# A change to a kernel

A Trainium2 kernel in raw Bass. Each change is traced through the code before it is run; then its result is given, and at the end why.

## The inputs

The reference program's inputs, by name, type and shape:

~~~text
x: float32 [128, 128, 2048]
itok_B_0_15: int32 [128]
itok_B_8_3872: int32 [128]
L0_cond_weights: float32 [16, 128, 128]
L1_cond_log_dt: float32 [128]
L1_cond_C: float32 [128, 64, 2]
L1_cond_log_A_real: float32 [128, 64]
L1_cond_A_imag: float32 [128, 64]
L1_cond_D: float32 [128]
~~~

## The kernel

This version passes the check below. Parts that the changes do not touch are left out, as marked.

~~~python
import concourse.bass as bass
from concourse import mybir
from contextlib import ExitStack
B, H, T = 128, 128, 2048
P = 128
N = 64
NCOND = 16
CHUNK = 256
NSEG = 2
SEG = T // NSEG
NCH = SEG // CHUNK
NBLK = SEG // P
BANK = 512
NQ = SEG // BANK
SLOTS = 4
GROUPS = H // SLOTS
AHEAD = 4
ROWS_FIRST = B + AHEAD
SETUP = 2, 4, 19, 20, 28, 29
ROW_GROUPS = (B - AHEAD) // SLOTS
PAD = 1024
PIECE = 256
COPIES = 16
KROW = P + CHUNK
ROUND = 12582912.0
LOG2E = 1.4426950408889634
LN2 = (0.693359375, -2.12194440e-4)
TWO_PI = (6.28125, 1.9350051879882812e-3, 3.019915981956752e-7)
INV_2PI = 0.15915494309189535
SIN_SCALE = 6.283185
EXP_POLY = [1 / 5040, 1 / 720, 1 / 120, 1 / 24, 1 / 6, 0.5, 1.0, 1.0]
HIGH, LOW = 17, 16
NEXP = HIGH + LOW
NTRIG = 2 * NEXP
COL_P1, COL_P2, COL_Q1, COL_Q2 = 0, HIGH, 2 * HIGH, 2 * HIGH + LOW
COL_M, COL_R, COL_DP = NTRIG, NTRIG + 2, NTRIG + 4
NCOL = NTRIG + 5
HS = 16
C_EYE, C_SWAP, C_ONES, C_TAU, C_OFF, C_EXP, C_DELTA = 0, 128, 256, 384, 384 + NTRIG, 384 + 2 * NTRIG, 384 + 2 * NTRIG + NEXP
NCONST = C_DELTA + CHUNK
def s4d_program(nc, x, cond, length, weights, log_dt, c_in, log_a_real, a_imag, d_in, const_in, out):
    fp32, fp32r, int32, uint8 = mybir.dt.float32, mybir.dt.float32r, mybir.dt.int32, mybir.dt.uint8
    ALU = mybir.AluOpType
    ACT = mybir.ActivationFunctionType
    x1_dram = [nc.dram_tensor(f"x1_scratch{i}", (B, H * SEG + PAD), fp32, kind="Internal").ap() for i in range(NSEG)]
    k_dram = nc.dram_tensor("k_scratch", (H, COPIES, 3 * KROW), fp32, kind="Internal").ap()
    b_dram = nc.dram_tensor("b_scratch", (H, P, 4 * P), fp32, kind="Internal").ap()
    edge_dram = nc.dram_tensor("edge_scratch", (H, P, B), fp32, kind="Internal").ap()
    ctx = ExitStack()
    with ctx:
        def sb(name, shape, dt=fp32):
            return ctx.enter_context(nc.sbuf_tensor(name, shape, dt))
        def sem(name):
            return ctx.enter_context(nc.semaphore(name))
        views = ExitStack()
        tile_r = [views.enter_context(nc.sbuf_tensor(f"tile_r{i}", [P, SEG], fp32r)) for i in range(SLOTS)]
# ... lines 57 to 60 left out
        row_x = [sb(f"row_x{i}", [P, SEG]) for i in range(SLOTS)]
# ... lines 62 to 99 left out
        def early(name, shape):
            return set_up.enter_context(nc.sbuf_tensor(name, shape, fp32))
# ... lines 102 to 116 left out
        x_hi = [sb(f"x_hi{i}", [P, SEG], fp32r) for i in range(2)]
        x_lo = [sb(f"x_lo{i}", [P, SEG], fp32r) for i in range(2)]
        w_hi = [sb(f"w_hi{i}", [P, P], fp32r) for i in range(2)]
        w_lo = [sb(f"w_lo{i}", [P, P], fp32r) for i in range(2)]
        bank = [ctx.enter_context(nc.psum_tensor(f"bank{i}", [P, BANK], fp32)) for i in range(8)]
# ... lines 122 to 132 left out
        row_halved = sem("row_halved")
        row_split = sem("row_split")
        row_made = sem("row_made")
# ... lines 136 to 170 left out
        u_ready = sem("u_ready")
        s_made = sem("s_made")
        s_ready = sem("s_ready")
        s_half = sem("s_half")
        s_split = sem("s_split")
        y_made = sem("y_made")
        y_seen = sem("y_seen")
        y_taken = sem("y_taken")
# ... lines 179 to 193 left out
        def row_groups(eng, group, *setup):
            group(0)
            for first, last, share in zip((1,) + SETUP, SETUP + (GROUPS,), setup + (None,)):
                with eng.Fori(first, last) as g:
                    group(g)
                if share:
                    share()
            for g in range(GROUPS, ROWS_FIRST // SLOTS):
                group(g)
        def channel_groups(eng, group):
            group(0, 0, True)
            with eng.Fori(1, ROW_GROUPS - 1) as g:
                group(g, 0, True)
            group(ROW_GROUPS - 1, 0, True)
            for g in range(ROW_GROUPS, GROUPS):
                group(g, 0, False)
            with eng.Fori(GROUPS, NSEG * GROUPS - 1) as g:
                group(g, 1, False)
            group(NSEG * GROUPS - 1, 1, False)
        def later(g, j, seg, d):
            k, gd = g * SLOTS + (j + d), g + (j + d) // SLOTS
            if isinstance(g, int):
                if k >= NSEG * H:
                    return None
                seg = k // H
            return seg, k, gd
        def states_before(seg, k):
            return k * NCH if seg == 0 else k * (NCH - 1) + H
        def splits_before(seg, k):
            return k * (NCH - 1) if seg == 0 else k * NCH - H
        def mats_before(seg, k):
            return k * 2 if seg == 0 else k + H
        def e_before(seg, k):
            return k * 3
        block = ctx.enter_context(nc.Block())
        NSETUP = 7
        @block.sync
        def _(sp):
# ... lines 232 to 239 left out
            sp.dma_start(d_bc[:, :], d_in.rearrange("(a h) -> a h", a=1).to_broadcast([P, H])).then_inc(consts_in, 16)
            def load_row(n, j, seg, b):
                if not (isinstance(n, int) and n < SLOTS):
                    sp.wait_ge(row_made, n * NQ - (SLOTS - 1) * NQ)
                sp.dma_start(row_x[j][:, :], x[bass.ds(b, 1), :, seg * SEG:(seg + 1) * SEG].rearrange("a c t -> (a c) t")).then_inc(x_loaded[j], 16)
            def rows(g, seg):
                for j in range(SLOTS):
                    n = g * SLOTS + j
                    load_row(n, j, seg, n if seg == 0 else n - B)
            def load_x1(seg, k, j, gd):
                if isinstance(k, int) and k % H == 0:
                    for i in range(SLOTS):
                        sp.wait_ge(x1_stored[i], 16 * (B // SLOTS) * (seg + 1))
                if not (isinstance(k, int) and k < SLOTS):
                    sp.wait_ge(x2_stored[j], gd * 16)
                sp.dma_start(tile[j], x1_dram[seg][:, bass.ds(k * SEG - seg * H * SEG, SEG)]).then_inc(x1_loaded[j], 16)
            def store_kernel(k, j):
                i = j % 2
                sp.wait_ge(k_ready, k + 1)
                sp.dma_start(k_dram[bass.ds(k, 1), :, :].rearrange("a s w -> (a s) w"), k_rows[i][:, :, :].rearrange("s n w -> s (n w)")).then_inc(k_stored[i], 16)
            def load_toeplitz(seg, k, j, gd):
                if seg == 0:
                    sp.wait_ge(k_stored[j % 2], gd * 32 + (j // 2 + 1) * 16)
                else:
                    sp.wait_ge(y_made, k * NQ - 3 * NQ)
                row = k_dram[bass.ds(k - seg * H, 1), 0:1, 0:1]
                for n, dst, first in ((1, t_hi[j][:, :].bitcast(fp32), 0), (2, t_lo[j][:, :].bitcast(fp32), 0), (0, toep[j][:, :], P)):
                    skewed = bass.AP(row.tensor, row.offset + (n * KROW + first), [[3 * KROW + P // COPIES, COPIES], [1, P // COPIES], [1, CHUNK - first]])
                    sp.dma_start(dst, skewed).then_inc(toep_loaded[j], 16)
            def store_x2(seg, k, j):
                sp.wait_ge(y_taken, k * NQ + NQ)
                sp.dma_start(out[:, bass.ds(k - seg * H, 1), seg * SEG:(seg + 1) * SEG].rearrange("b a t -> b (a t)"), tile[j]).then_inc(x2_stored[j], 16)
            def load_edge(k, j):
                i = j % 2
                if isinstance(k, int) and k < H + 2:
                    sp.wait_ge(edge_saved[i], 16 * (H // 2))
                else:
                    sp.wait_ge(y_made, k * NQ - NQ)
                sp.dma_start(edge[i][:, :], edge_dram[bass.ds(k - H, 1), :, :].rearrange("a n b -> (a n) b")).then_inc(edge_loaded[i], 16)
            def store_b(k, j):
                sp.wait_ge(b_ready, k + 1)
                sp.dma_start(b_dram[bass.ds(k, 1), :, :].rearrange("a s n -> (a s) n"), b_mat[j][:, :, :, :].bitcast(fp32).rearrange("s h a n -> s (h a n)")).then_inc(b_stored[j], 16)
            def load_b(k, j):
                if isinstance(k, int) and k < H + SLOTS:
                    sp.wait_ge(b_stored[j], 16 * GROUPS)
                sp.wait_ge(y_made, k * NQ - 3 * NQ)
                sp.dma_start(b_mat[j][:, :, :, :].bitcast(fp32).rearrange("s h a n -> s (h a n)"), b_dram[bass.ds(k - H, 1), :, :].rearrange("a s n -> (a s) n")).then_inc(b_loaded[j], 16)
            rows(0, 0)
            with sp.Fori(1, SETUP[-1] + 1) as g:
                rows(g, 0)
            sp.wait_ge(pads_zeroed, 2)
            for k in range(2):
                store_kernel(k, k)
                store_b(k, k)
            with sp.Fori(SETUP[-1] + 1, GROUPS) as g:
                rows(g, 0)
            for g in range(GROUPS, ROWS_FIRST // SLOTS):
                rows(g, 1)
            load_toeplitz(0, 0, 0, 0)
            sp.wait_ge(par_ready, 1)
            for k in range(3):
                load_x1(0, k, k, 0)
            for n in range(ROWS_FIRST, ROWS_FIRST + 3):
                load_row(n, n % SLOTS, 1, n - B)
            def channels(g, seg, with_rows):
                for j in range(SLOTS):
                    k = g * SLOTS + j
                    after, then, third = (later(g, j, seg, d) for d in (1, 2, 3))
                    j1, j2, j3 = ((j + d) % SLOTS for d in (1, 2, 3))
                    if after and after[0] == 0:
                        load_toeplitz(0, k + 1, j1, after[2])
                    if then and then[0] == 1:
                        load_toeplitz(1, k + 2, j2, then[2])
                    if third and third[0] == 1:
                        load_b(k + 3, j3)
                    if with_rows and not (isinstance(g, int) and k + 3 >= B - AHEAD):
                        load_row(k + ROWS_FIRST + 3, j3, 1, k + AHEAD + 3)
                    if after and after[0] == 0 and not (isinstance(k, int) and k == 0):
                        store_b(k + 1, j1)
                    if then and then[0] == 0:
                        store_kernel(k + 2, j2)
                    if third:
                        load_x1(third[0], third[1], j3, third[2])
                    if seg == 0:
                        sp.wait_ge(s_ready, states_before(0, k) + NCH)
                        sp.dma_start(edge_dram[bass.ds(k, 1), :, :].rearrange("a n b -> (a n) b"), edge[j % 2][:, :]).then_inc(edge_saved[j % 2], 16)
                    if then and then[0] == 1:
                        load_edge(k + 2, j2)
                    store_x2(seg, k, j)
            channel_groups(sp, channels)
            for j in range(SLOTS):
                sp.wait_ge(x2_stored[j], 16 * NSEG * GROUPS)
        @block.gpsimd
        def _(pool):
            done = [0]
            def link(ins):
                done[0] += 1
                ins.then_inc(pool_step, 1)
                pool.wait_ge(pool_step, done[0])
            for i in range(2):
                pool.memset(k_rows[i][:, :, CHUNK:KROW], 0.0).then_inc(pads_zeroed, 1)
# ... lines 341 to 344 left out
            def bc(ap, k):
                return ap.unsqueeze(2).to_broadcast([P, HS, k])
# ... lines 347 to 368 left out
            def make_e(seg, k, j):
                if not (isinstance(k, int) and k < SLOTS):
                    pool.wait_ge(y_made, k * NQ - 3 * NQ)
                    pool.wait_ge(e_ready, e_before(seg, k))
                if seg == 0:
# ... lines 374 to 391 left out
            def split_row(m, j):
                i = j % 2
                pool.wait_ge(row_halved, m + 1)
                pool.tensor_tensor(w_lo[i][:, :], w_sel[j][:, :], w_hi[i][:, :].bitcast(fp32), ALU.subtract)
                for at in range(0, SEG, PIECE):
                    cols = slice(at, at + PIECE)
                    last = pool.tensor_tensor(x_lo[i][:, cols], row_x[j][:, cols], x_hi[i][:, cols].bitcast(fp32), ALU.subtract)
                last.then_inc(row_split, 1)
            for m in range(2):
                split_row(m, m)
            def channels(g, with_rows):
                for j in range(SLOTS):
                    make_e(0, g * SLOTS + j, j)
                    if with_rows or j < 2:
                        split_row(g * SLOTS + (j - 2), (j + 2) % SLOTS)
            with pool.Fori(1, ROW_GROUPS) as g:
# ... lines 408 to 414 left out
        def _(act):
            def base_sines():
                act.wait_ge(base_arg, 1)
                nc.scalar.activation(trig_out[:, :, :], trig_arg[:, :, :], ACT.Sin, scale=SIN_SCALE).then_inc(base_trig, 1)
            def pick_w(n, j):
                if isinstance(n, int) and n == 0:
                    act.wait_ge(w_ready, 1)
                if not (isinstance(n, int) and n < SLOTS):
                    act.wait_ge(row_made, n * NQ - (SLOTS - 1) * NQ)
                which = act.value_load(cond_sb[0:1, bass.ds(n, 1)], min_val=0, max_val=NCOND - 1)
                nc.scalar.activation(w_sel[j][:, :], w_all[:, bass.ds(which, 1), :].rearrange("c k d -> c (k d)"), ACT.Copy).then_inc(w_picked, 1)
            def halve_x(m, j, q):
                i, n, cols = j % 2, m + ROWS_FIRST, slice(q * BANK, (q + 1) * BANK)
                if q == 0:
                    act.wait_ge(x_loaded[j], n * 4 + (16 - j * 4))
                ins = nc.scalar.activation(x_hi[i][:, cols], row_x[j][:, cols], ACT.Copy)
                if q == NQ - 1:
                    ins.then_inc(row_halved, 1)
            def condition_of(m):
                return act.value_load(cond_sb[0:1, bass.ds(m + ROWS_FIRST, 1)], min_val=0, max_val=NCOND - 1)
            def halve_w(m, j, which):
                n = m + ROWS_FIRST
                act.wait_ge(row_made, n * NQ - NQ)
                w = w_all[:, bass.ds(which, 1), :].rearrange("c k d -> c (k d)")
                nc.scalar.activation(w_sel[j][:, :], w, ACT.Copy)
                nc.scalar.activation(w_hi[j % 2][:, :], w, ACT.Copy)
            def take_row(n, j, q, from_bank):
                if q == 0 and not (isinstance(n, int) and n < SLOTS):
                    act.wait_ge(x1_stored[j], n * 4 - j * 4)
                act.wait_ge(row_made, n * NQ + (q + 1))
                nc.scalar.activation(row_y[j][:, q * BANK:(q + 1) * BANK], from_bank[:, :], ACT.Copy).then_inc(row_taken, 1)
            def store_row(n, j, seg, b):
                act.wait_ge(row_taken, n * NQ + NQ)
                act.dma_start(x1_dram[seg][bass.ds(b, 1), 0:H * SEG].rearrange("a (h t) -> (a h) t", t=SEG), row_y[j][:, :]).then_inc(x1_stored[j], 16)
            def rows(g):
                for j in range(SLOTS):
                    n = g * SLOTS + j
                    for q in range(NQ):
                        take_row(n, j, q, bank[(j % 2) * NQ + q])
                        if q == 0:
                            pick_w(n + 2, (j + 2) % SLOTS)
                    if isinstance(g, int) and g >= GROUPS:
                        store_row(n, j, 1, n - B)
                    else:
                        store_row(n, j, 0, n)
            def keep_parameters():
                act.wait_ge(turned_done, 5)
                for n, dst in enumerate((ar_t[:, :], f_t[:, :], table[:, :, COL_M], table[:, :, COL_M + 1])):
                    last = nc.scalar.activation(dst, bank[4][:, n * P:(n + 1) * P], ACT.Copy)
                last.then_inc(turned_kept, 1)
                nc.scalar.activation(ck_all[:, :, 0], bank[5][:, 0:P], ACT.Copy).then_inc(turned_kept, 1)
            def make_sines(half):
                act.wait_ge(sin_arg, H // HS)
                part = table[:, half * (H // 2):(half + 1) * (H // 2), 0:NTRIG]
                nc.scalar.activation(part, part, ACT.Sin, scale=SIN_SCALE).then_inc(sin_done, 1)
            def keep_b(k, j):
                act.wait_ge(gen_made, k + 1)
                act.wait_ge(k_made, k + 1)
                if not (isinstance(k, int) and k < SLOTS):
                    act.wait_ge(b_stored[j], k * 4 - j * 4)
                nc.scalar.activation(b_hi[j], b_part, ACT.Copy).then_inc(b_half, 1)
            def halve_e(seg, k, j):
                act.wait_ge(e_ready, e_before(seg, k) + 3)
                nc.scalar.activation(e_hi[j][:, :], e_mat[j][:, :], ACT.Copy).then_inc(e_half, 1)
            def first_matrices(k):
                for e in ((0, 1), (2,))[k]:
                    halve_e(0, e, e)
                keep_b(k, k)
            act.wait_ge(consts_in, 16 * (NSETUP + 1))
            act.wait_ge(w_in, 32)
            nc.scalar.activation(eye_r[:, :], eye, ACT.Copy).then_inc(eye_made, 1)
            pick_w(0, 0)
            pick_w(1, 1)
            row_groups(act, rows, base_sines, keep_parameters, lambda: make_sines(0), lambda: make_sines(1), lambda: first_matrices(0), lambda: first_matrices(1))
            def keep_u(k, j, q):
                act.wait_ge(u_made, k * NQ + (q + 1))
                blocks = t_bank[q][:, :].rearrange("s (k b) -> s k b", b=B)
                nc.scalar.activation(u_odd[j % 2][:, 2 * q:2 * q + 2, :], blocks[:, 1::2, :], ACT.Copy)
                nc.scalar.activation(u_hi[j % 2][:, 4 * q:4 * q + 4, :], blocks, ACT.Copy).then_inc(u_half, 1)
            def keep_s(seg, k, j, c):
                made = states_before(seg, k) + c
                act.wait_ge(s_made, made)
                if c == NCH and not (isinstance(k, int) and k < 2):
                    act.wait_ge(edge_saved[j % 2], k * 8 - j % 2 * 8)
                dst = edge[j % 2] if c == NCH else state[c]
                nc.scalar.activation(dst[:, :], s_bank[j % 2][:, (c - 1) * P:c * P], ACT.Copy).then_inc(s_ready, 1)
                if c < NCH:
                    act.wait_ge(s_ready, made)
                    nc.scalar.activation(s_hi[c][:, :], state[c][:, :], ACT.Copy).then_inc(s_half, 1)
            def halve_edge(k, j, gd):
                act.wait_ge(edge_loaded[j % 2], gd * 32 + (j // 2 + 1) * 16 - 16 * H // 2)
                act.wait_ge(y_made, k * NQ)
                nc.scalar.activation(s_hi[0][:, :], edge[j % 2][:, :], ACT.Copy).then_inc(s_half, 1)
            for q in range(NQ):
                keep_u(0, 0, q)
            halve_w(0, 0, condition_of(0))
            for q in range(NQ):
                halve_x(0, 0, q)
            def channels(g, seg, with_rows):
                for j in range(SLOTS):
                    k = g * SLOTS + j
                    j1, j2 = (j + 1) % SLOTS, (j + 2) % SLOTS
                    after, then, third = (later(g, j, seg, d) for d in (1, 2, 3))
                    if seg == 1:
                        halve_edge(k, j, g)
                    next_row = with_rows and not (isinstance(g, int) and k + 1 >= B - AHEAD)
                    if next_row:
                        which = condition_of(k + 1)
                    keep_s(seg, k, j, 1)
                    if next_row:
                        halve_w(k + 1, j1, which)
                        halve_x(k + 1, j1, 0)
                    if after:
                        keep_u(k + 1, j1, 0)
                    keep_s(seg, k, j, 2)
                    if after:
                        keep_u(k + 1, j1, 1)
                    keep_s(seg, k, j, 3)
                    if with_rows:
                        take_row(k + ROWS_FIRST, j, 0, row_bank)
                    if next_row:
                        halve_x(k + 1, j1, 1)
                    if then and then[0] == 0:
                        keep_b(k + 2, j2)
                    if third:
                        halve_e(third[0], k + 3, (j + 3) % SLOTS)
                    if seg == 0:
                        keep_s(seg, k, j, NCH)
                    if with_rows:
                        take_row(k + ROWS_FIRST, j, 1, row_bank)
                        store_row(k + ROWS_FIRST, j, 1, k + AHEAD)
            channel_groups(act, channels)
        @block.vector
        def _(dve):
            done = [0]
            def link(ins):
                done[0] += 1
                ins.then_inc(dve_step, 1)
                dve.wait_ge(dve_step, done[0])
            v = nc.vector
# ... lines 555 to 586 left out
            def complex_mult(o_re, o_im, a_re, a_im, b_re, b_im, conj=False):
                link(v.tensor_tensor(w0, a_re, b_re, ALU.mult))
                link(v.tensor_tensor(w1, a_im, b_im, ALU.mult))
                link(v.tensor_tensor(o_re, w0, w1, ALU.add if conj else ALU.subtract))
                link(v.tensor_tensor(w0, a_im, b_re, ALU.mult))
                link(v.tensor_tensor(w1, a_re, b_im, ALU.mult))
                link(v.tensor_tensor(o_im, w0, w1, ALU.subtract if conj else ALU.add))
# ... lines 594 to 618 left out
            dve.sem_inc(decay_done, 1)
            def mats(seg, k, j):
                i, p = j % 2, par[j]
                dve.wait_ge(par_ready, k + 1)
                if seg == 0 and not (isinstance(k, int) and k < 2):
                    dve.wait_ge(gen_made, k - 1)
                if not (isinstance(k, int) and k < 4):
                    dve.wait_ge(y_made, k * NQ - 3 * NQ)
                def pairs(dst, col):
                    return v.tensor_tensor(dst[:, :].rearrange("p (a n) -> p a n", a=2), halves[:, :].unsqueeze(1).to_broadcast([P, 2, N]),
                                           p[:, col:col + 2].unsqueeze(2).to_broadcast([P, 2, N]), ALU.mult)
                pairs(r_mat[j], COL_R).then_inc(mats_ready, 1)
                if seg == 0:
                    pairs(m_mat[i], COL_M).then_inc(mats_ready, 1)
            def keep_k(k, j):
                i = j % 2
                dve.wait_ge(gen_made, k + 1)
                if not (isinstance(k, int) and k < 2):
                    dve.wait_ge(k_stored[i], k * 8 - i * 8)
                v.scalar_tensor_tensor(k_rows[i][:, 0, 0:CHUNK], delta[0:COPIES, CHUNK - 1::-1], par[j][0:COPIES, COL_DP:COL_DP + 1],
                                       k_part[0:COPIES, :], ALU.mult, ALU.add).then_inc(k_made, 1)
            def halve_k(k, j):
                row = k_rows[j % 2]
                dve.wait_ge(k_made, k + 1)
                v.tensor_copy(row[:, 1, 0:CHUNK].bitcast(fp32r), row[:, 0, 0:CHUNK]).then_inc(k_half, 1)
            def split_k(k, j):
                row = k_rows[j % 2]
                dve.wait_ge(k_half, k + 1)
                v.tensor_tensor(row[:, 2, 0:CHUNK].bitcast(fp32r), row[:, 0, 0:CHUNK], row[:, 1, 0:CHUNK], ALU.subtract).then_inc(k_ready, 1)
            def split_b(k, j):
                dve.wait_ge(b_half, k + 1)
                v.tensor_tensor(b_lo[j], b_part, b_hi[j].bitcast(fp32), ALU.subtract).then_inc(b_ready, 1)
            def split_e(k, j):
                dve.wait_ge(e_half, k + 1)
                v.tensor_tensor(e_lo[j][:, :], e_mat[j][:, :], e_hi[j][:, :].bitcast(fp32), ALU.subtract).then_inc(e_split, 1)
            def split_u(k, j, q):
                dve.wait_ge(u_half, k * NQ + (q + 1))
                blocks = slice(4 * q, 4 * q + 4)
                v.tensor_tensor(u_lo[j % 2][:, blocks, :], t_bank[q][:, :].rearrange("s (k b) -> s k b", b=B),
                                u_hi[j % 2][:, blocks, :].bitcast(fp32), ALU.subtract).then_inc(u_ready, 1)
            def split_s(seg, k, j, c):
                dve.wait_ge(s_half, splits_before(seg, k) + (c + seg))
                whole = edge[j % 2] if c == 0 else state[c]
                v.tensor_tensor(s_lo[c][:, :], whole[:, :], s_hi[c][:, :].bitcast(fp32), ALU.subtract).then_inc(s_split, 1)
            def take_y(seg, k, j, q):
                dve.wait_ge(y_made, k * NQ + (q + 1))
                dve.sem_inc(y_seen, 1)
                cols = slice(q * BANK, (q + 1) * BANK)
                v.copy_predicated(tile[j][:, cols], mask[:, seg * SEG + q * BANK:seg * SEG + (q + 1) * BANK], y_bank[q][:, :]).then_inc(y_taken, 1)
            dve.wait_ge(pads_zeroed, 2)
            for k in range(2):
                mats(0, k, k)
                split_e(k, k)
            for k in range(2):
                keep_k(k, k)
                halve_k(k, k)
                split_k(k, k)
                split_b(k, k)
                if k == 0:
                    mats(0, 2, 2)
                    split_e(2, 2)
            for q in range(NQ):
                split_u(0, 0, q)
            def channels(g, seg, with_rows):
                for j in range(SLOTS):
                    k = g * SLOTS + j
                    j1, j2 = (j + 1) % SLOTS, (j + 2) % SLOTS
                    after, then = later(g, j, seg, 1), later(g, j, seg, 2)
                    if seg == 1:
                        split_s(seg, k, j, 0)
                    split_s(seg, k, j, 1)
                    third = later(g, j, seg, 3)
                    if third:
                        mats(third[0], k + 3, (j + 3) % SLOTS)
                    if then and then[0] == 0:
                        keep_k(k + 2, j2)
                    if after:
                        split_u(k + 1, j1, 0)
                    split_s(seg, k, j, 2)
                    if then and then[0] == 0:
                        halve_k(k + 2, j2)
                    if after:
                        split_u(k + 1, j1, 1)
                    if then and then[0] == 0:
                        split_k(k + 2, j2)
                    split_s(seg, k, j, 3)
                    take_y(seg, k, j, 0)
                    if then and then[0] == 0:
                        split_b(k + 2, j2)
                    if third:
                        split_e(k + 3, (j + 3) % SLOTS)
                    take_y(seg, k, j, 1)
            channel_groups(dve, channels)
        @block.tensor
        def _(pe):
            mm = nc.tensor.matmul
            pe.wait_ge(w_in, 32)
            def turn_parameters():
                pe.wait_ge(base_done, 1)
                for n in range(5):
                    nc.tensor.transpose(bank[4 + n // 4][:, (n % 4) * P:(n % 4 + 1) * P], turned[:, n, :], eye).then_inc(turned_done, 1)
            def row_product(n, j, q, to_bank):
                if q == 0:
                    pe.wait_ge(x_loaded[j], n * 4 + (16 - j * 4))
                    pe.wait_ge(w_picked, n + 1)
                if not (isinstance(n, int) and n < 2):
                    pe.wait_ge(row_taken, n * NQ + (q + 1 - 2 * NQ))
                mm(to_bank[:, :], w_sel[j][:, :], row_x[j][:, q * BANK:(q + 1) * BANK], start=True, stop=True).then_inc(row_made, 1)
            def rows(g):
                for j in range(SLOTS):
                    for q in range(NQ):
                        row_product(g * SLOTS + j, j, q, bank[(j % 2) * NQ + q])
            def turn(k, j, q):
                if not (isinstance(k, int) and k == 0):
                    pe.wait_ge(u_ready, k * NQ + (q - 1))
                for n in range(4):
                    at = (4 * q + n) * P
                    ins = nc.tensor.transpose(t_bank[q][:, n * P:(n + 1) * P].bitcast(fp32r), tile_r[j][:, at:at + P], eye_r[:, :])
                ins.then_inc(u_made, 1)
            def make_mats(k, j):
                i = j % 2
                pe.wait_ge(e_ready, e_before(0, k) + 3)
                pe.wait_ge(mats_ready, mats_before(0, k) + 2)
                pe.wait_ge(e_split, k + 1)
                if not (isinstance(k, int) and k == 0):
                    pe.wait_ge(b_ready, k)
                split_mm(k_part, ck[i][:, 0:1].to_broadcast([P, P]), ck[i][:, 1:2].to_broadcast([P, P]), e_hi[j][:, :], e_lo[j][:, :], start=True, stop=True)
                for p in range(2):
                    ins = mm(b_part[:, p, :], e_mat[j][:, p * P:(p + 1) * P], m_mat[i][:, :], start=True, stop=True)
                ins.then_inc(gen_made, 1)
            def split_mm(to, w_hi, w_lo, m_hi, m_lo, start, stop):
                mm(to, w_hi, m_hi, start=start, stop=False, skip_group_check=True)
                mm(to, w_hi, m_lo, start=False, stop=False, skip_group_check=True)
                return mm(to, w_lo, m_hi, start=False, stop=stop, skip_group_check=True)
            def row_in_parts(m, j, q):
                i, cols = j % 2, slice(q * BANK, (q + 1) * BANK)
                if q == 0:
                    pe.wait_ge(row_split, m + 1)
                pe.wait_ge(row_taken, m * NQ + (ROWS_FIRST * NQ + q))
                split_mm(row_bank[:, :], w_hi[i][:, :], w_lo[i][:, :], x_hi[i][:, cols], x_lo[i][:, cols], start=True, stop=True).then_inc(row_made, 1)
            def drive(seg, k, j):
                i, n = j % 2, NCH - seg
                if seg == 0:
                    pe.wait_ge(b_ready, k + 1)
                else:
                    pe.wait_ge(b_loaded[j], k * 4 + (16 - j * 4 - 4 * H))
                pe.wait_ge(u_ready, k * NQ + NQ)
                if not (isinstance(k, int) and k < 2):
                    pe.wait_ge(s_ready, states_before(seg, k - 1))
                u = [a[i][:, :, :].rearrange("s (c p) b -> s c p b", p=2)[:, 0:n, :, :] for a in (u_hi, u_lo)]
                for p in range(2):
                    ins = split_mm(s_bank[i][:, 0:n * P], b_hi[j][:, p, :], b_lo[j][:, p, :], u[0][:, :, p, :], u[1][:, :, p, :],
                                   start=(p == 0), stop=(p == 1))
                if seg == 0:
                    ins.then_inc(s_made, 1)
            def advance(seg, k, j, c):
                if c == 0:
                    pe.wait_ge(edge_loaded[j % 2], k * 8 + (16 - j % 2 * 8 - 8 * H))
                    whole = edge[j % 2]
                else:
                    pe.wait_ge(s_ready, states_before(seg, k) + c)
                    whole = state[c]
                mm(s_bank[j % 2][:, c * P:(c + 1) * P], r_mat[j][:, :], whole[:, :], start=False, stop=True, skip_group_check=True).then_inc(s_made, 1)
            def chunk_columns(c):
                return y_bank[c // 2][:, (c % 2) * CHUNK:(c % 2 + 1) * CHUNK]
            def from_chunk(k, j, c):
                i, y = j % 2, chunk_columns(c)
                split_mm(y, u_hi[i][:, 2 * c, :], u_lo[i][:, 2 * c, :], t_hi[j][:, CHUNK - 1::-1], t_lo[j][:, CHUNK - 1::-1], start=(c % 2 == 0), stop=False)
                mm(y[:, P:CHUNK], u_odd[i][:, c, :], toep[j][:, P - 1::-1], start=False, stop=True, skip_group_check=True)
            def from_state(seg, k, j, c):
                pe.wait_ge(s_split, splits_before(seg, k) + (c + seg))
                ins = split_mm(chunk_columns(c), s_hi[c][:, :], s_lo[c][:, :], e_hi[j][:, CHUNK - 1::-1], e_lo[j][:, CHUNK - 1::-1], start=False, stop=True)
                if c % 2:
                    ins.then_inc(y_made, 1)
            def channels(g, seg, with_rows):
                for j in range(SLOTS):
                    k = g * SLOTS + j
                    j1, j2 = (j + 1) % SLOTS, (j + 2) % SLOTS
                    after, then = later(g, j, seg, 1), later(g, j, seg, 2)
                    drive(seg, k, j)
                    if seg == 1:
                        pe.wait_ge(mats_ready, mats_before(1, k) + 1)
                    pe.wait_ge(toep_loaded[j], k * 12 + (48 - j * 12))
                    pe.wait_ge(e_split, k + 1)
                    for c in range(NCH):
                        if c >= 1 - seg and c < NCH - seg:
                            advance(seg, k, j, c)
                        if c % 2 == 0 and not (isinstance(k, int) and k == 0):
                            pe.wait_ge(y_taken, k * NQ + (c // 2 - 1))
                        from_chunk(k, j, c)
                        if c - 1 >= 1 - seg:
                            from_state(seg, k, j, c - 1)
                        if c == 0 and then and then[0] == 0:
                            make_mats(k + 2, j2)
                        if c == 0 and after:
                            pe.wait_ge(x1_loaded[j1], after[2] * 16 + 16)
                            for q in range(NQ):
                                turn(k + 1, j1, q)
                        if with_rows and c % 2:
                            row_in_parts(k, j, c // 2)
                    from_state(seg, k, j, NCH - 1)
            row_groups(pe, rows, None, turn_parameters, None, None, lambda: make_mats(0, 0), lambda: make_mats(1, 1))
            pe.wait_ge(turned_kept, 2)
            pe.wait_ge(row_taken, ROWS_FIRST * NQ)
            pe.wait_ge(x1_loaded[0], 16)
            pe.wait_ge(eye_made, 1)
            for q in range(NQ):
                turn(0, 0, q)
            channel_groups(pe, channels)
_INS = ["x", "itok_B_0_15", "itok_B_8_3872", "L0_cond_weights", "L1_cond_log_dt", "L1_cond_C",
        "L1_cond_log_A_real", "L1_cond_A_imag", "L1_cond_D"]
def _constants(np):
    c = np.zeros((P, NCONST), np.float32)
    rows = np.arange(P)
    c[rows, C_EYE + rows] = 1.0
# ... lines 834 to 843 left out
def kernel(**inputs):
# ... lines 845 to 849 left out
    for name, a in [(n, np.ascontiguousarray(inputs[n])) for n in _INS] + [("constants", _constants(np))]:
        arrays[f"in_{name}"] = a
        args.append(nc.dram_tensor(f"in_{name}", a.shape, mybir.dt.from_np(a.dtype), kind="ExternalInput").ap())
    out = nc.dram_tensor("out_0", (B, H, T), mybir.dt.float32, kind="ExternalOutput").ap()
# ... lines 854 to 857 left out
~~~

## The check

Each version is built for the chip and then run in the instruction-level simulator with its race detector on. The run must end, and the outputs must be finite and agree with the reference within bounds. A version can fail by a data race, a semaphore race, a deadlock, NaN or inf, wrong values, a read of memory that it has not written, or a refusal by the build. The simulator fills memory that was never written with NaN and refuses most reads of bytes that still belong to an earlier tile.

## Change 1, to the kernel above

~~~diff
--- before.py
+++ after.py
@@ -274,7 +274,8 @@
                 if isinstance(k, int) and k < H + 2:
                     sp.wait_ge(edge_saved[i], 16 * (H // 2))
                 else:
-                    sp.wait_ge(y_made, k * NQ - NQ)
+                    sp.wait_ge(s_split, k * NCH - (2 * NCH + H - 1))
+                    sp.wait_ge(s_made, k * (NCH - 1) + (H + 1 - 2 * (NCH - 1)))
                 sp.dma_start(edge[i][:, :], edge_dram[bass.ds(k - H, 1), :, :].rearrange("a n b -> (a n) b")).then_inc(edge_loaded[i], 16)
             def store_b(k, j):
                 sp.wait_ge(b_ready, k + 1)
@@ -288,14 +289,15 @@
             with sp.Fori(1, SETUP[-1] + 1) as g:
                 rows(g, 0)
             sp.wait_ge(pads_zeroed, 2)
-            for k in range(2):
+            for k in range(3):
                 store_kernel(k, k)
                 store_b(k, k)
             with sp.Fori(SETUP[-1] + 1, GROUPS) as g:
                 rows(g, 0)
             for g in range(GROUPS, ROWS_FIRST // SLOTS):
                 rows(g, 1)
-            load_toeplitz(0, 0, 0, 0)
+            for k in range(2):
+                load_toeplitz(0, k, k, 0)
             sp.wait_ge(par_ready, 1)
             for k in range(3):
                 load_x1(0, k, k, 0)
@@ -306,25 +308,25 @@
                     k = g * SLOTS + j
                     after, then, third = (later(g, j, seg, d) for d in (1, 2, 3))
                     j1, j2, j3 = ((j + d) % SLOTS for d in (1, 2, 3))
-                    if after and after[0] == 0:
-                        load_toeplitz(0, k + 1, j1, after[2])
-                    if then and then[0] == 1:
-                        load_toeplitz(1, k + 2, j2, then[2])
+                    if with_rows and not (isinstance(g, int) and k + 3 >= B - AHEAD):
+                        load_row(k + ROWS_FIRST + 3, j3, 1, k + AHEAD + 3)
+                    if then and then[0] == 0 and not (isinstance(k, int) and k == 0):
+                        store_b(k + 2, j2)
+                    if then:
+                        load_toeplitz(then[0], k + 2, j2, then[2])
+                    if then and then[0] == 1 and not (isinstance(k, int) and k < H):
+                        load_edge(k + 2, j2)
                     if third and third[0] == 1:
                         load_b(k + 3, j3)
-                    if with_rows and not (isinstance(g, int) and k + 3 >= B - AHEAD):
-                        load_row(k + ROWS_FIRST + 3, j3, 1, k + AHEAD + 3)
-                    if after and after[0] == 0 and not (isinstance(k, int) and k == 0):
-                        store_b(k + 1, j1)
-                    if then and then[0] == 0:
-                        store_kernel(k + 2, j2)
                     if third:
-                        load_x1(third[0], third[1], j3, third[2])
+                        load_x1(third[0], k + 3, j3, third[2])
                     if seg == 0:
                         sp.wait_ge(s_ready, states_before(0, k) + NCH)
                         sp.dma_start(edge_dram[bass.ds(k, 1), :, :].rearrange("a n b -> (a n) b"), edge[j % 2][:, :]).then_inc(edge_saved[j % 2], 16)
-                    if then and then[0] == 1:
+                    if then and then[0] == 1 and isinstance(k, int) and k < H:
                         load_edge(k + 2, j2)
+                    if third and third[0] == 0:
+                        store_kernel(k + 3, j3)
                     store_x2(seg, k, j)
             channel_groups(sp, channels)
             for j in range(SLOTS):
@@ -426,6 +428,7 @@
             def halve_x(m, j, q):
                 i, n, cols = j % 2, m + ROWS_FIRST, slice(q * BANK, (q + 1) * BANK)
                 if q == 0:
+                    act.wait_ge(row_made, n * NQ - NQ)
                     act.wait_ge(x_loaded[j], n * 4 + (16 - j * 4))
                 ins = nc.scalar.activation(x_hi[i][:, cols], row_x[j][:, cols], ACT.Copy)
                 if q == NQ - 1:
@@ -433,8 +436,6 @@
             def condition_of(m):
                 return act.value_load(cond_sb[0:1, bass.ds(m + ROWS_FIRST, 1)], min_val=0, max_val=NCOND - 1)
             def halve_w(m, j, which):
-                n = m + ROWS_FIRST
-                act.wait_ge(row_made, n * NQ - NQ)
                 w = w_all[:, bass.ds(which, 1), :].rearrange("c k d -> c (k d)")
                 nc.scalar.activation(w_sel[j][:, :], w, ACT.Copy)
                 nc.scalar.activation(w_hi[j % 2][:, :], w, ACT.Copy)
@@ -505,39 +506,38 @@
                 act.wait_ge(edge_loaded[j % 2], gd * 32 + (j // 2 + 1) * 16 - 16 * H // 2)
                 act.wait_ge(y_made, k * NQ)
                 nc.scalar.activation(s_hi[0][:, :], edge[j % 2][:, :], ACT.Copy).then_inc(s_half, 1)
+            keep_b(2, 2)
             for q in range(NQ):
                 keep_u(0, 0, q)
-            halve_w(0, 0, condition_of(0))
             for q in range(NQ):
                 halve_x(0, 0, q)
+            halve_w(0, 0, condition_of(0))
             def channels(g, seg, with_rows):
                 for j in range(SLOTS):
                     k = g * SLOTS + j
-                    j1, j2 = (j + 1) % SLOTS, (j + 2) % SLOTS
-                    after, then, third = (later(g, j, seg, d) for d in (1, 2, 3))
+                    j1, j3 = (j + 1) % SLOTS, (j + 3) % SLOTS
+                    after, third = later(g, j, seg, 1), later(g, j, seg, 3)
+                    next_row = with_rows and not (isinstance(g, int) and k + 1 >= B - AHEAD)
+                    if next_row:
+                        for q in range(NQ):
+                            halve_x(k + 1, j1, q)
+                        which = condition_of(k + 1)
                     if seg == 1:
                         halve_edge(k, j, g)
-                    next_row = with_rows and not (isinstance(g, int) and k + 1 >= B - AHEAD)
-                    if next_row:
-                        which = condition_of(k + 1)
                     keep_s(seg, k, j, 1)
                     if next_row:
                         halve_w(k + 1, j1, which)
-                        halve_x(k + 1, j1, 0)
-                    if after:
-                        keep_u(k + 1, j1, 0)
                     keep_s(seg, k, j, 2)
-                    if after:
-                        keep_u(k + 1, j1, 1)
+                    if third:
+                        halve_e(third[0], k + 3, j3)
+                    for q in range(NQ):
+                        if after:
+                            keep_u(k + 1, j1, q)
                     keep_s(seg, k, j, 3)
                     if with_rows:
                         take_row(k + ROWS_FIRST, j, 0, row_bank)
-                    if next_row:
-                        halve_x(k + 1, j1, 1)
-                    if then and then[0] == 0:
-                        keep_b(k + 2, j2)
-                    if third:
-                        halve_e(third[0], k + 3, (j + 3) % SLOTS)
+                    if third and third[0] == 0:
+                        keep_b(k + 3, j3)
                     if seg == 0:
                         keep_s(seg, k, j, NCH)
                     if with_rows:
@@ -669,7 +669,7 @@
             for k in range(2):
                 mats(0, k, k)
                 split_e(k, k)
-            for k in range(2):
+            for k in range(3):
                 keep_k(k, k)
                 halve_k(k, k)
                 split_k(k, k)
@@ -682,31 +682,28 @@
             def channels(g, seg, with_rows):
                 for j in range(SLOTS):
                     k = g * SLOTS + j
-                    j1, j2 = (j + 1) % SLOTS, (j + 2) % SLOTS
-                    after, then = later(g, j, seg, 1), later(g, j, seg, 2)
+                    j1, j3 = (j + 1) % SLOTS, (j + 3) % SLOTS
+                    after, third = later(g, j, seg, 1), later(g, j, seg, 3)
+                    makes = third and third[0] == 0
                     if seg == 1:
                         split_s(seg, k, j, 0)
                     split_s(seg, k, j, 1)
-                    third = later(g, j, seg, 3)
                     if third:
-                        mats(third[0], k + 3, (j + 3) % SLOTS)
-                    if then and then[0] == 0:
-                        keep_k(k + 2, j2)
-                    if after:
-                        split_u(k + 1, j1, 0)
+                        mats(third[0], k + 3, j3)
                     split_s(seg, k, j, 2)
-                    if then and then[0] == 0:
-                        halve_k(k + 2, j2)
-                    if after:
-                        split_u(k + 1, j1, 1)
-                    if then and then[0] == 0:
-                        split_k(k + 2, j2)
+                    if third:
+                        split_e(k + 3, j3)
+                    for q in range(NQ):
+                        if after:
+                            split_u(k + 1, j1, q)
                     split_s(seg, k, j, 3)
+                    if makes:
+                        keep_k(k + 3, j3)
                     take_y(seg, k, j, 0)
-                    if then and then[0] == 0:
-                        split_b(k + 2, j2)
-                    if third:
-                        split_e(k + 3, (j + 3) % SLOTS)
+                    if makes:
+                        halve_k(k + 3, j3)
+                        split_b(k + 3, j3)
+                        split_k(k + 3, j3)
                     take_y(seg, k, j, 1)
             channel_groups(dve, channels)
         @block.tensor
@@ -793,8 +790,8 @@
             def channels(g, seg, with_rows):
                 for j in range(SLOTS):
                     k = g * SLOTS + j
-                    j1, j2 = (j + 1) % SLOTS, (j + 2) % SLOTS
-                    after, then = later(g, j, seg, 1), later(g, j, seg, 2)
+                    j1, j3 = (j + 1) % SLOTS, (j + 3) % SLOTS
+                    after, third = later(g, j, seg, 1), later(g, j, seg, 3)
                     drive(seg, k, j)
                     if seg == 1:
                         pe.wait_ge(mats_ready, mats_before(1, k) + 1)
@@ -806,10 +803,10 @@
                         if c % 2 == 0 and not (isinstance(k, int) and k == 0):
                             pe.wait_ge(y_taken, k * NQ + (c // 2 - 1))
                         from_chunk(k, j, c)
+                        if c == 2 and third and third[0] == 0:
+                            make_mats(k + 3, j3)
                         if c - 1 >= 1 - seg:
                             from_state(seg, k, j, c - 1)
-                        if c == 0 and then and then[0] == 0:
-                            make_mats(k + 2, j2)
                         if c == 0 and after:
                             pe.wait_ge(x1_loaded[j1], after[2] * 16 + 16)
                             for q in range(NQ):
@@ -818,6 +815,7 @@
                             row_in_parts(k, j, c // 2)
                     from_state(seg, k, j, NCH - 1)
             row_groups(pe, rows, None, turn_parameters, None, None, lambda: make_mats(0, 0), lambda: make_mats(1, 1))
+            make_mats(2, 2)
             pe.wait_ge(turned_kept, 2)
             pe.wait_ge(row_taken, ROWS_FIRST * NQ)
             pe.wait_ge(x1_loaded[0], 16)
~~~

### Trace

1. The hunks in diff order.
 - `load_edge`: the later-trip wait on `y_made` becomes waits on `s_split` and `s_made`; it guards `edge[i]`.
 - SP prologue: `store_kernel`/`store_b` now run for k = 0, 1, 2, touching `k_rows`, `b_mat`, `k_stored`, `b_stored`; `load_toeplitz` now runs for k = 0, 1.
 - SP channel loop: row loads first, `store_b(k + 2)`, `load_toeplitz(k + 2)`, `load_edge` moved, `store_kernel(k + 3)` late.
 - `halve_x` gains the wait on `row_made`; `halve_w` loses it.
 - ACT prologue: `keep_b(2, 2)` added, and `halve_w(0, ...)` moved behind `halve_x(0, ...)`.
 - ACT channel loop: both `halve_x` pieces before `halve_w`; `halve_e` and `keep_u` moved; `keep_b(k + 3)`.
 - DVE prologue: `keep_k`, `halve_k`, `split_k`, `split_b` for k = 0, 1, 2. DVE loop: the same for k + 3.
 - PE: `make_mats(k + 3)` at c == 2, and a new `make_mats(2, 2)` after `row_groups`.

2. The edge wait, first expression trip: g = 32, j = 0, k = 128, so `load_edge(130, 2)`. The values are s_split >= 520 - 135 = 385 and s_made >= 390 + 129 - 6 = 513. `edge[0]` was last used by channel 128. `splits_before(1, 128)` is 384, and `split_s(1, 128, 0, 0)` is the 385th split, so DVE has read `edge[0]` by then. It also waited on `s_half`, so ACT's copy has finished. For `s_made`, seg 0 gives 128·4 = 512, and `advance(1, 128, j, 0)` makes 513. The PE read is covered too. These counts close.

3. SP prologue, k = 2. `store_kernel(2, 2)` does `sp.wait_ge(k_ready, k + 1)`, which is k_ready >= 3; `store_b(2, 2)` waits for b_ready >= 3. What has SP loaded by then? `rows(0, 0)` and `with sp.Fori(1, SETUP[-1] + 1)`, with SETUP[-1] = 29: groups 0 to 29, rows 0 to 119. Groups 30 and 31 come from `with sp.Fori(SETUP[-1] + 1, GROUPS)`, and group 32 from the loop after it. Both stand behind the k = 2 waits on the same engine.

4. Who raises `k_ready` to 3? Only `split_k`, on DVE. For k = 2 it waits for k_half >= 3, from `halve_k(2, 2)`, which waits for k_made >= 3, from `keep_k(2, 2)`, whose first wait is `dve.wait_ge(gen_made, k + 1)`, so gen_made >= 3. `gen_made` rises once per `make_mats`. Calls 0 and 1 are the last two shares of `row_groups` on PE; the third is the new `make_mats(2, 2)`.

5. Where does that call stand? After `row_groups(pe, rows, ...)` returns. With SETUP = 2, 4, 19, 20, 28, 29 the shares fall after groups 1, 3, 18, 19, 27 and 28. `make_mats(0, 0)` follows group 27 and `make_mats(1, 1)` follows group 28. Then come `Fori(29, 32)`, that is groups 29, 30, 31, and then group 32. So `make_mats(2, 2)` needs PE to finish groups 30, 31 and 32.

6. Can PE pass group 30 with SP stopped? `row_product(120, 0, 0, ...)` waits for `x_loaded[0]` >= 120·4 + 16 = 496. Slot 0 has been loaded once per group in 0 to 29, 30 times, so its value is 30·16 = 480. Only `load_row` raises `x_loaded`, and the load of row 120 is behind `store_kernel(2, 2)` on SP. PE stays at row 120.

7. Does another increment break the cycle? SP's earlier stores k = 0, 1 need gen_made 1 and 2, which arrive after groups 27 and 28, and those groups are loaded. `keep_k(2, 2)` also wants k_stored[0] >= 16, which `store_kernel(0, 0)` provides. `mats(0, 2, 2)` and `split_e(2, 2)` run in DVE's k == 0 trip, so they do not help or hinder. Nothing else increments `gen_made`, `k_ready` or `x_loaded` in the printed lines. The cycle is SP (k_ready 3) → DVE (gen_made 3) → PE (x_loaded[0] 496) → SP. ACT stops as well: in `rows` it waits for `row_made` of row 120, and its `keep_b(2, 2)` stands after `row_groups`. No timing breaks this.

8. The ACT reorder, a separate question: what does `row_halved` now prove? `split_row` on the Pool waits for `row_halved` >= m + 1, then reads `w_sel[j]` and `w_hi[i]`. The increment hangs on `halve_x` with q == NQ - 1. Before, `halve_w` was issued ahead of that piece. Now `halve_x(0, 0, 0)` and `halve_x(0, 0, 1)` precede `halve_w(0, ...)`, and in the loop `halve_x(k + 1, ...)` precedes `halve_w(k + 1, ...)`. Nothing in `split_row` waits for the two weight copies. The Pool can read `w_sel` and `w_hi` while ACT is still writing them, or before. That is an unordered access, a second fault. It sits after `keep_b(2, 2)`, which waits for gen_made >= 3, so the run never reaches it.

9. The `row_made` wait moved into `halve_x` at q == 0 still precedes `halve_w` on ACT: n = 133 for m = 1 asks row_made >= 264, so the products of row 132 and its predecessors' use of `w_hi` in the other parity are over. The removed wait is therefore not lost.

10. The Toeplitz load two channels ahead: in channel k, `load_toeplitz(0, k + 2, j2, ...)` overwrites slot (k + 2) % 4, used by channel k - 2. SP passed `store_x2(seg, k - 1, ...)`, which waits for y_taken >= k·NQ, so channel k - 1, and hence k - 2, was finished on PE. The source kernel k + 2 was stored by `store_kernel` in channel k - 1, or in the prologue for k = 0, and `k_stored` is awaited. Closed.

11. Prologue and loop indices agree elsewhere: `store_b(k + 2)` skips k = 0 since store 2 is in the prologue; `keep_k(k + 3)`, `keep_b(k + 3)` and `make_mats(k + 3)` start at 3. In the loop `make_mats(k + 3)` waits for b_ready >= k + 3, given by `split_b(k + 2)` of the channel before. No further cycle appears there.

12. Weighing. The Pool race in step 8 is possible but lies behind a blocked ACT. The wait in step 3 is met earlier and holds on every schedule: SP needs the third kernel before it loads the last three row groups, and PE builds the third kernel only after those rows. The forecast is a deadlock in the row phase, with SP at `k_ready` >= 3 and PE at `x_loaded[0]` >= 496.

Verdict before the run: it deadlocks (chance of passing: 2 in 100).

### Result

The version deadlocked.

~~~text
DeadlockException: Deadlock detected!
simulate(): machine quiescent with 16 timeline(s) still parked — deadlock:
  core 0 I-1260: parked on SemWait { wait: SyncWait { sync_type: semaphore, id: 114, ant_name: Some("row_halved"), wait_mode: sem_ge_imm, wait_value: Some(1), wait_reg: None }, receive_overhead_ns: 35 }
  core 0 I-131: parked on SemWait { wait: SyncWait { sync_type: semaphore, id: 155, ant_name: Some("k_ready"), wait_mode: sem_ge_imm, wait_value: Some(3), wait_reg: None }, receive_overhead_ns: 0 }
  core 0 I-2638: parked on SemWait { wait: SyncWait { sync_type: semaphore, id: 116, ant_name: Some("row_made"), wait_mode: sem_ge_reg, wait_value: None, wait_reg: Some("Activation_tmp_2635") }, receive_overhead_ns: 8 }
  core 0 I-4775: parked on SemWait { wait: SyncWait { sync_type: semaphore, id: 140, ant_name: Some("gen_made"), wait_mode: sem_ge_imm, wait_value: Some(3), wait_reg: None }, receive_overhead_ns: 11 }
[cut]
~~~

## Trying a fix

Steps 3 to 7 found it: I-131's `k_ready` 3 is SP's `store_kernel(2, 2)`, and I-4775's `gen_made` 3 waits on `make_mats(2, 2)`. SP must load every row group before these stores. Step 8's early `row_halved` increment is mended too, moved behind both weight copies.

~~~diff
--- before.py
+++ after.py
@@ -290,5 +290,5 @@
                 rows(g, 0)
             sp.wait_ge(pads_zeroed, 2)
-            for k in range(3):
+            for k in range(2):
                 store_kernel(k, k)
                 store_b(k, k)
@@ -299,4 +299,6 @@
             for k in range(2):
                 load_toeplitz(0, k, k, 0)
+            store_kernel(2, 2)
+            store_b(2, 2)
             sp.wait_ge(par_ready, 1)
             for k in range(3):
@@ -431,7 +433,5 @@
                     act.wait_ge(row_made, n * NQ - NQ)
                     act.wait_ge(x_loaded[j], n * 4 + (16 - j * 4))
-                ins = nc.scalar.activation(x_hi[i][:, cols], row_x[j][:, cols], ACT.Copy)
-                if q == NQ - 1:
-                    ins.then_inc(row_halved, 1)
+                nc.scalar.activation(x_hi[i][:, cols], row_x[j][:, cols], ACT.Copy)
             def condition_of(m):
                 return act.value_load(cond_sb[0:1, bass.ds(m + ROWS_FIRST, 1)], min_val=0, max_val=NCOND - 1)
@@ -439,5 +439,5 @@
                 w = w_all[:, bass.ds(which, 1), :].rearrange("c k d -> c (k d)")
                 nc.scalar.activation(w_sel[j][:, :], w, ACT.Copy)
-                nc.scalar.activation(w_hi[j % 2][:, :], w, ACT.Copy)
+                nc.scalar.activation(w_hi[j % 2][:, :], w, ACT.Copy).then_inc(row_halved, 1)
             def take_row(n, j, q, from_bank):
                 if q == 0 and not (isinstance(n, int) and n < SLOTS):
~~~

SP now issues rows 120 to 131 before waiting for `k_ready` 3, so PE can reach `make_mats(2, 2)`. `halve_w` follows both `halve_x` pieces everywhere, so `row_halved` still rises once per row and now covers all four copies. `k_stored[0]` reaches 32 before channel 0's `load_toeplitz` needs it. The main risk is a race in the reordered channel loop, or a buffer reuse in left-out lines, that the deadlock hid. Chance of passing: 80 in 100.

The patched version passed the check.

The run confirms that the moved stores end the deadlock and that no race or wrong value shows behind it; the patched version was not run on a chip. The patch cures the fault and keeps the change. As in change 1, all three `load_x1` calls of the prologue stand behind SP's waits for `k_ready` and `b_ready` 3. By the code the stores could stand after them; that order was not run. No run tested the `row_halved` hunks alone, so they rest on the code.

## Why change 1 failed

The deciding rule is in the code: each engine's waits are met in program order, so a wait must not stand ahead of the loads that its own producer needs. Before the change, SP stored only kernels 0 and 1 there, and PE made both within groups already loaded.

The second rule is that an increment proves nothing that its engine issues after it; the first kernel issued `halve_w` before the final `halve_x`. A chip would hang too: the Trainium skill, on debugging hangs, names unsatisfiable semaphore waits as a cause (not run).

The trace in hindsight. Steps 3 to 7 decided it, and the run of the patched version bears them out.

Step 9 is false in "the products of row 132 and its predecessors' use": `row_made` >= 264 covers rows 0 to 131. Row 132's two products raise 265 and 266. The wait still suffices, because `w_hi` alternates by parity and row 131 lies two before row 133.

Step 8's second fault is real by the code, but no run reached it; I-1260 shows `row_halved` still short of 1. The patched version does not have it: `row_halved` now hangs on the `w_hi` copy, the last of the row's copies for the split on ACT.

Steps 4, 6 and 7 took it that the left-out lines do not raise `k_ready`, `gen_made` or `x_loaded`; the deadlock agrees with that.

To carry over. When a prologue loop gains a trip, follow that trip's wait through every engine to its producer, and check whether the producer needs work that the waiting engine issues only later. When a copy is moved past the instruction that carries a semaphore increment, recheck what that increment still proves.
